# A change to a kernel

A Trainium2 kernel in Tile. Each change is traced through the code before it is run; then its result is given, and at the end why.

## The inputs

From the reference program:

~~~python
kernel_name = 'mk_gnn_ffn_d1_gnn_r8_7d8d88'
~~~

The reference program's inputs, by name, type and shape:

~~~text
x: float32 [1250, 512]
src: int32 [40000]
dst: int32 [40000]
L0_gnn_W1: float32 [512, 16]
L0_gnn_b1: float32 [16]
L0_gnn_W2: float32 [16, 512]
L0_gnn_b2: float32 [512]
L0_ffn_Wr: float32 [512, 8]
L0_ffn_br: float32 [8]
L0_ffn_W1: float32 [8, 512, 256]
L0_ffn_b1: float32 [8, 256]
L0_ffn_W2: float32 [8, 256, 512]
L0_ffn_b2: float32 [8, 512]
~~~

## The kernel

This version passes the check below.

~~~python
from contextlib import ExitStack
import concourse.bass as bass
import concourse.tile as tile
from concourse import mybir
from concourse.masks import make_identity
from concourse._compat import with_exitstack
F32 = mybir.dt.float32
F32R = mybir.dt.float32r
BF16 = mybir.dt.bfloat16
F16 = mybir.dt.float16
I32 = mybir.dt.int32
AF = mybir.ActivationFunctionType
ALU = mybir.AluOpType
AX = mybir.AxisListType
PSUM = bass.MemoryType.PSUM
DRAM = bass.MemoryType.DRAM
P = 125
NT = 10
N = P * NT
NCH = 320
BLOCKS = [(0, 128, 8), (128, 128, 12), (256, 64, 4)]
SPANS = [(0, 64, 6, 8), (64, 128, 8, 6), (128, 192, 10, 4), (192, 256, 12, 4), (256, 320, 4, 8)]
G = 16
ROFF = [0, 8, 20]
NREL = 24
PADL = 6
BW = 636
D = 512
KD = D // 128
F = 16
NE = 8
H = 256
EPS = 1e-5
LNC = [(0, 500), (500, 1000), (1000, 1250)]
C_R, C_W, C_M = F, F + NE, F + NE + F + 1
NA = C_M + 1
NS = 17
NS0 = 14
KZ = 65
KB = 32 + NE
NX = NA - C_R
DX = D + 2
NW = D + NX
@with_exitstack
def gnn_ffn_kernel(
    ctx: ExitStack,
    tc: tile.TileContext,
    x: bass.AP,
    xT: bass.AP,
    src: bass.AP,
    dst: bass.AP,
    g_w1: bass.AP,
    g_b1: bass.AP,
    g_w2: bass.AP,
    g_b2: bass.AP,
    f_wr: bass.AP,
    f_br: bass.AP,
    f_w1: bass.AP,
    f_b1: bass.AP,
    f_w2: bass.AP,
    f_b2: bass.AP,
    out: bass.AP,
):
    nc = tc.nc
    V = nc.vector
    A = nc.scalar
    MM = nc.tensor.matmul
    ctx.enter_context(tc.manual_schedule())
    ctx.enter_context(nc.allow_low_precision(reason="whole numbers, exact in their types"))
    const = ctx.enter_context(tc.tile_pool(name="const", bufs=1))
    dram = ctx.enter_context(tc.tile_pool(name="dram", bufs=1, space=DRAM))
    res = ctx.enter_context(tc.tile_pool(name="res", bufs=1))
    ps = ctx.enter_context(tc.tile_pool(name="ps", bufs=1, space=PSUM))
    rp = ctx.enter_context(tc.tile_pool(name="rp", bufs=1))
    build = ExitStack()
    Cp = build.enter_context(tc.tile_pool(name="Cp", bufs=1, side="right"))
    wk = build.enter_context(tc.tile_pool(name="wk", bufs=1, side="right"))
    edges = ExitStack()
    ed = edges.enter_context(tc.tile_pool(name="ed", bufs=1, side="right"))
    first = ExitStack()
    xp = first.enter_context(tc.tile_pool(name="xp", bufs=1))
    wtile = const.tile([128, 512], BF16, name="wtile")
    V.memset(wtile, 0.0)
    act0 = const.tile([128, 1], F32, name="act0")
    V.memset(act0, 1.0)
    A.activation(act0, act0, AF.Sqrt)
    def keep_warm(dest, n):
        for _ in range(n):
            MM(dest, wtile[:, :128], wtile[:, :dest.shape[1]], start=True, stop=True)
    pwarm = ps.tile([128, 512], F32, name="pwarm", tag="A", bufs=3)
    keep_warm(pwarm, 11)
    idx = {}
    for name, a in (("src", src), ("dst", dst)):
        idx[name] = const.tile([128, 3, P], I32, name=f"idx_{name}")
        nc.sync.dma_start(idx[name][:, 0:2, :],
                          a[64 * P:].rearrange("(b q p) -> q b p", b=2, p=P))
        nc.sync.dma_start(idx[name][:, 2, :], a[:128 * P].rearrange("(q p) -> q p", p=P))
    wa = const.tile([128, KD, NA], F32, name="wa")
    w17 = xp.tile([F + 1, D], F32, name="w17", tag="junk")
    nc.sync.dma_start(w17[:F], g_w2)
    nc.sync.dma_start(w17[F:], g_b2[None, :])
    nc.sync.dma_start(wa[:, :, :F], g_w1.rearrange("(k p) f -> p k f", p=128))
    nc.sync.dma_start(wa[:, :, C_R:C_W], f_wr.rearrange("(k p) e -> p k e", p=128))
    xs = res.tile([P, NT, D], F32, name="xs")
    xTs = xp.tile([128, KD, N], F32, name="xTs")
    for name, T0, T1 in (("T", 0, 1), ("x", 0, 1), ("T", 1, 2), ("x", 1, 2), ("T", 2, 3), ("x", 2, 5)):
        if name == "x":
            for p0, p1 in ((0, 112), (112, P)):
                nc.sync.dma_start(
                    xs[p0:p1, 2 * T0:2 * T1, :].rearrange("p (T j) d -> p T (j d)", j=2),
                    x.rearrange("(T p j) d -> p T (j d)", j=2, p=P)[p0:p1, T0:T1])
        else:
            n0, n1 = LNC[T0]
            nc.sync.dma_start(xTs[:, :, n0:n1], xT[:, :, n0:n1])
    w1 = res.tile([128, NE, KD, H], F32, name="w1")
    for e in range(NE):
        nc.sync.dma_start(w1[:, e], f_w1[e].rearrange("(k p) h -> p k h", p=128))
    ident = const.tile([128, 128], F32, name="ident")
    make_identity(nc, ident)
    identb = const.tile([128, 128], BF16, name="identb")
    A.copy(identb, ident)
    iota16 = ed.tile([128, 128, G], BF16, name="iota16")
    nc.gpsimd.iota(iota16, pattern=[[1, 128], [0, G]], base=0, channel_multiplier=0,
                   allow_small_or_imprecise_dtypes=True)
    ones512 = ed.tile([128, 128], F32, name="ones512")
    nc.gpsimd.memset(ones512, 1.0 / D)
    nc.gpsimd.memset(wa[:, :, C_M:], 1.0 / D)
    lim = const.tile([128, 3], F32, name="lim")
    nc.gpsimd.memset(lim[:64, 1:2], 9.0)
    nc.gpsimd.memset(lim[64:, 1:2], 11.0)
    nc.gpsimd.memset(lim[:64, 0:1], 5.0)
    nc.gpsimd.memset(lim[64:, 0:1], 7.0)
    nc.gpsimd.memset(lim[:64, 2:3], 3.0)
    nc.gpsimd.memset(lim[64:, 2:3], 8192.0)
    one = const.tile([128, 1], F32, name="one")
    nc.gpsimd.memset(one, 1.0)
    eps = const.tile([128, 1], F32, name="eps")
    nc.gpsimd.memset(eps, EPS)
    onesb = const.tile([128, 128], BF16, name="onesb")
    nc.gpsimd.memset(onesb, 1.0)
    iota_x = ed.tile([128, BW], F16, name="iota_x")
    nc.gpsimd.iota(iota_x, pattern=[[1, BW]], base=-PADL, channel_multiplier=0,
                   allow_small_or_imprecise_dtypes=True)
    iota_row = const.tile([128, 128], F32, name="iota_row")
    nc.gpsimd.iota(iota_row, pattern=[[1, 128]], base=0, channel_multiplier=0,
                   allow_small_or_imprecise_dtypes=True)
    iota_p = const.tile([128, 1], F32, name="iota_p")
    nc.gpsimd.iota(iota_p, pattern=[[0, 1]], base=0, channel_multiplier=1,
                   allow_small_or_imprecise_dtypes=True)
    iota_pi = const.tile([128, 1], I32, name="iota_pi")
    nc.gpsimd.iota(iota_pi, pattern=[[0, 1]], base=0, channel_multiplier=1)
    ta = const.tile([P, NT], F32, name="ta")
    nc.gpsimd.iota(ta.rearrange("p (T j) -> p T j", j=2), pattern=[[250, 5], [1, 2]], base=1,
                   channel_multiplier=2, allow_small_or_imprecise_dtypes=True)
    iota_s = const.tile([P, NS, NT], F32, name="iota_s")
    nc.gpsimd.iota(iota_s, pattern=[[1, NS], [0, NT]], base=0, channel_multiplier=0,
                   allow_small_or_imprecise_dtypes=True)
    gb1 = const.tile([P, F], F32, name="gb1")
    br = const.tile([P, NE], F32, name="br")
    wraw = xp.tile([KZ, NW], F32, name="wraw")
    fbr = xp.tile([KB, H + D], F32, name="fbr")
    nc.gpsimd.memset(wraw[:, :D], 0.0)
    nc.gpsimd.memset(fbr, 0.0)
    def late_loads():
        nc.sync.dma_start(gb1, g_b1[None, :].to_broadcast([P, F]))
        nc.sync.dma_start(br, f_br[None, :].to_broadcast([P, NE]))
        for i in range(3):
            nc.sync.dma_start(wraw[16 * i:16 * i + 16, :D], g_w2)
        for i in (48, 64):
            nc.sync.dma_start(wraw[i:i + 1, :D], g_b2[None, :])
        for i in (0, 32):
            nc.sync.dma_start(fbr[i:i + NE, :H], f_b1)
            nc.sync.dma_start(fbr[i:i + NE, H:], f_b2)
    isb = rp.tile([KB, 1], F32, name="isb")
    isi = rp.tile([KB, 1], I32, name="isi")
    reset = rp.tile([P, NE, NT], BF16, name="reset")
    reset_e = rp.tile([P, NT, NE], BF16, name="reset_e")
    tri = rp.tile([P, 128], BF16, name="tri")
    ones9 = rp.tile([128, NE + 1], F32, name="ones9")
    nti = rp.tile([128, NE + 1], I32, name="nti")
    wst = rp.tile([KZ, NW], F32R, name="wst")
    fb = rp.tile([KB, H + D], F32R, name="fb")
    z = rp.tile([P, NT, KZ], F32, name="z")
    def small_constants():
        V.tensor_scalar(isi, iota_pi[:KB], 31, None, op0=ALU.bitwise_and)
        V.tensor_scalar(tri, iota_row[:P], iota_p[:P], -1.0, op0=ALU.is_le, op1=ALU.mult)
        V.tensor_copy(isb, isi)
        V.memset(reset, 1.0)
        V.memset(reset_e, 1.0)
        V.memset(ones9, 1.0)
        V.memset(nti, 0)
        V.memset(reset[:, :, 0:1], 0.0)
        V.memset(reset_e[:, :, 0:1], 0.0)
        V.memset(z[:, :, 48:KZ], 0.0)
        V.memset(z[:, :, 48:KZ:16], 1.0)
        V.memset(a2[:, :, F:], 1.0)
    def weights_router():
        pwT = ps.tile([128, KD, KZ], F32, name="pwT", tag="m", bufs=3)
        for k in range(KD):
            nc.tensor.transpose(pwT[:, k, :], wraw[:, k * 128:(k + 1) * 128], ident[:KZ, :KZ])
        wT = xp.tile([128, KD, KZ], F32, name="wT")
        A.copy(wT, pwT)
        pwr = ps.tile([KZ, NX], F32, name="pwr", tag="m", bufs=3)
        for k in range(KD):
            MM(pwr, wT[:, k, :], wa[:, k, C_R:], start=(k == 0), stop=(k == KD - 1))
        A.copy(wraw[:, D:], pwr)
    def weights_parts():
        for w, raw, r0, r1 in ((wst, wraw, 32, 49), (fb, fbr, 32, KB)):
            A.copy(w, raw)
            V.tensor_sub(w[r0:r1], raw[r0:r1], w[r0:r1].bitcast(F32))
    def split_index(pool, i, name):
        half = pool.tile([128, 3, P], I32, name=f"half_{name}", tag=f"t0{name}")
        V.tensor_scalar(half, i, 1, None, op0=ALU.arith_shift_right)
        q = pool.tile([128, 3, P], I32, name=f"q_{name}", tag=f"t1{name}")
        V.tensor_scalar(q, half, 8389.0, None, op0=ALU.mult)
        par = pool.tile([128, 3, P], I32, name=f"par_{name}")
        V.tensor_scalar(par, i, 1, None, op0=ALU.bitwise_and)
        V.tensor_scalar(q, q, 20, None, op0=ALU.arith_shift_right)
        return half, q, par
    def index_lo(pool, half, q, name):
        lo = pool.tile([128, 3, P], BF16, name=f"lo_{name}")
        V.scalar_tensor_tensor(lo, q, -float(P), half, op0=ALU.mult, op1=ALU.add)
        return lo
    def index_hi(pool, q, par, name):
        hi = pool.tile([128, 3, P], BF16, name=f"hi_{name}")
        V.scalar_tensor_tensor(hi, q, 2.0, par, op0=ALU.mult, op1=ALU.add)
        return hi
    def by_edge(pool, v, name, dt):
        p_ = ps.tile([P, NCH], v.dtype, name=f"pe_{name}", tag="m", bufs=3)
        for b in range(3):
            m0, n, _ = BLOCKS[b]
            nc.tensor.transpose(p_[:, m0:m0 + n], v[:n, b, :],
                                (identb if v.dtype == BF16 else ident)[:n, :n])
        v_ = pool.tile([P, NCH], dt, name=f"e_{name}")
        A.copy(v_, p_)
        return v_
    def bc(v, n=F):
        return v[:, :, None].to_broadcast([P, NT, n])
    phc = res.tile([P, NT, NA], F32, name="phc")
    ss = res.tile([P, NT], F32, name="ss")
    a2 = res.tile([P, NT, F + 1], F32, name="a2")
    x1 = res.tile([P, 2, NT], F32, name="x1")
    r1 = res.tile([P, 2, NT], F32, name="r1")
    sc = res.tile([P, NT], F32, name="sc")
    dinv = r1[:, 0]
    dinv2 = res.tile([P, NT], F32, name="dinv2")
    b1d = res.tile([P, NT, F], F32, name="b1d")
    C = [Cp.tile([128, 10 * W, n], BF16, name=f"C{b}") for b, (m0, n, W) in enumerate(BLOCKS)]
    B = [Cp.tile([n, BW], BF16, name=f"B{b}") for b, (m0, n, W) in enumerate(BLOCKS)]
    cnt = [Cp.tile([n, W // 2, 2], BF16, name=f"cnt{b}") for b, (m0, n, W) in enumerate(BLOCKS)]
    flag = wk.tile([1, 1], I32, name="flag")
    half, q, par = split_index(ed, idx["src"], "f")
    lo = index_lo(ed, half, q, "f")
    e_lo = by_edge(ed, lo, "lo", BF16)
    dmin = ed.tile([128, 3], I32, name="dmin")
    V.tensor_reduce(dmin, idx["dst"], axis=AX.X, op=ALU.min)
    dm2 = ed.tile([128, 3], I32, name="dm2")
    V.tensor_scalar(dm2, dmin, 1, None, op0=ALU.arith_shift_right)
    nd20 = ed.tile([128, 3], F32, name="nd20")
    V.tensor_scalar(nd20, dm2, -20.0, None, op0=ALU.mult)
    hi = index_hi(ed, q, par, "f")
    rel10 = ed.tile([128, 3, P], BF16, name="rel10")
    for b in range(3):
        A.activation(rel10[:, b], idx["dst"][:, b], AF.Identity, scale=10.0, bias=nd20[:, b:b + 1])
    small_constants()
    cb = ed.tile([128, 3, P], BF16, name="cb")
    V.tensor_add(cb, rel10, hi)
    pw = ps.tile([128, KD, F + 1], F32, name="pw", tag="m", bufs=3)
    for k in range(KD):
        nc.tensor.transpose(pw[:, k, :], w17[:, k * 128:(k + 1) * 128], ident[:F + 1, :F + 1])
    e_cb = by_edge(ed, cb, "cb", BF16)
    A.copy(wa[:, :, C_W:C_M], pw)
    pc = ps.tile([128, C_M], F32, name="pc", tag="m", bufs=3)
    for k in range(KD):
        MM(pc, ones512, wa[:, k, :C_M], start=(k == 0), stop=(k == KD - 1))
    olo = [ed.tile([P, 128, G], BF16, name=f"olo{i}") for i in range(2)]
    ocb = [ed.tile([P, 120, G], BF16, name=f"ocb{i}") for i in range(2)]
    for i in range(2):
        nc.gpsimd.memset(olo[i][:, P:, :], 0.0)
    nc.gpsimd.memset(C[0][:, 60:80, 0:64], 0.0)
    nc.gpsimd.memset(C[1][:, 100:120, 0:64], 0.0)
    late_loads()
    groups = []
    for m0, m1, W, nb in SPANS:
        b = [i for i, (a, n, _) in enumerate(BLOCKS) if a <= m0 < a + n][0]
        groups += [(g, W, nb, b) for g in range(m0, m1, G)]
    chains = []
    def step(n):
        for _ in range(n):
            while chains:
                c = chains.pop(0)
                try:
                    next(c)
                except StopIteration:
                    continue
                chains.insert(min(2, len(chains)), c)
                break
    def onehots(i, n):
        g, W, nb, b = groups[i]
        V.tensor_tensor(olo[i % 2][:, :P, :], e_lo[:, None, g:g + G].to_broadcast([P, P, G]),
                        iota16[:P, :P, :], op=ALU.is_equal)
        step(n)
        V.tensor_tensor(ocb[i % 2][:, :10 * W, :],
                        e_cb[:, None, g:g + G].to_broadcast([P, 10 * W, G]),
                        iota16[:P, :10 * W, :], op=ALU.is_equal)
        step(n)
    def counts(i, warm=0):
        g, W, nb, b = groups[i]
        for s in range(0, G, nb):
            n = min(nb, G - s)
            pb = ps.tile([128, n, 10 * W], F32, name=f"pb{g}_{s}", tag="A", bufs=3)
            if s == 0:
                keep_warm(pb.rearrange("p c n -> p (c n)"), warm)
            for c in range(n):
                MM(pb[:, c, :], olo[i % 2][:, :, s + c], ocb[i % 2][:, :10 * W, s + c],
                   start=True, stop=True)
            mo = g + s - BLOCKS[b][0]
            A.copy(C[b][:, :10 * W, mo:mo + n], pb.rearrange("p c n -> p n c"))
    xw = wk.tile([NA, N], F32, name="xw")
    phs = {}
    nx0 = ed.tile([P, NT], F32, name="nx0")
    for t in range(0, NT, 2):
        nc.gpsimd.tensor_scalar(nx0[:, t:t + 2], xs[:, t:t + 2, 0], -1.0, None, op0=ALU.mult)
    def ln_w1(i):
        c, k = divmod(i, KD)
        n0, n1 = LNC[c]
        if k == 0:
            phs[c] = ps.tile([NA, 512], F32, name=f"ph{c}", tag="ph")
        MM(phs[c][:, :n1 - n0], wa[:, k, :], xTs[:, k, n0:n1], start=(k == 0), stop=(k == KD - 1))
        if k == KD - 1:
            A.copy(xw[:, n0:n1], phs[c][:, :n1 - n0])
    def ln_turn():
        pt = ps.tile([P, NT, NA], F32, name="pt", tag="pa")
        for t in range(NT):
            nc.tensor.transpose(pt[:, t, :], xw[:, t * P:t * P + P], ident[:NA, :NA])
        A.copy(phc, pt)
    junk = xp.tile([P, D], F32, name="junk", tag="junk")
    def ln_square(t):
        A.activation(junk, xs[:, t, :], AF.Square, bias=nx0[:, t:t + 1], accum_out=ss[:, t:t + 1])
    dm2f = ed.tile([128, 3], F32, name="dm2f")
    def count_rel(b, pcnt):
        m0, n, W = BLOCKS[b]
        ohr = ed.tile([P, W, n], BF16, name=f"ohr{b}", tag=("t0f", "ohr", "t1f")[b])
        V.tensor_tensor(
            ohr[:, :W, :n].rearrange("p w (g i) -> p w g i", i=G),
            e_rel[:, m0:m0 + n].rearrange("p (g i) -> p g i", i=G)[:, None].to_broadcast(
                [P, W, n // G, G]),
            iota16[:P, 0:10 * W:10, None, :].to_broadcast([P, W, n // G, G]), op=ALU.is_equal)
        for r in range(W):
            c = ROFF[b] + r
            MM(pcnt[:n, c:c + 1], ohr[:, r, :n], onesb[:P, :1], start=True, stop=True)
        A.copy(cnt[b].rearrange("p r j -> p (r j)"), pcnt[:n, ROFF[b]:ROFF[b] + W])
        V.tensor_scalar(B[b], iota_x[:n], dm2f[:n, b:b + 1], None, op0=ALU.is_equal)
    def window_ops(t):
        for b, (m0, n, W) in enumerate(BLOCKS):
            for r in range(W // 2):
                o = PADL + P * t - r
                yield b, r, B[b][:n, o:o + 128]
    def degree(pdeg, t):
        ops = list(window_ops(t))
        for i, (b, r, lhsT) in enumerate(ops):
            MM(pdeg[:, t, :], lhsT, cnt[b][:, r, :], start=(i == 0), stop=(i == len(ops) - 1))
    h3 = [wk.tile([P, NT, 3, F], BF16, name=f"h3_{i}") for i in range(2)]
    hf = wk.tile([P, NT, F], F32, name="hf")
    rest = wk.tile([P, NT, F], F32, name="rest")
    pa = {}
    JOBS = [(0, 0, 4), (0, 4, 8), (1, 0, 4), (1, 4, 8), (1, 8, 12), (2, 0, 4)]
    def first_parts(pdeg):
        V.tensor_scalar(x1[:, 0], pdeg[:P].rearrange("p t j -> p (t j)"), 1.0, None, op0=ALU.add)
        yield V.tensor_add(dm, phc[:, :, C_M], nx0)
        yield V.tensor_mul(dm, dm, dm)
        yield V.scalar_tensor_tensor(ss, dm, -float(D), ss, op0=ALU.mult, op1=ALU.add)
        V.tensor_scalar(x1[:, 1], ss, 1.0 / D, EPS, op0=ALU.mult, op1=ALU.add)
        yield A.activation(r1, x1, AF.Sqrt)
        yield
        yield V.reciprocal(r1, r1)
        yield V.tensor_mul(sc, r1[:, 0], r1[:, 1])
        V.tensor_mul(h3[0][:, :, 0, :], phc[:, :, :F], bc(sc))
        yield V.tensor_mul(hf, phc[:, :, :F], bc(sc))
        yield V.tensor_sub(rest, hf, h3[0][:, :, 0, :])
        yield V.tensor_copy(h3[0][:, :, 1, :], rest)
        yield V.tensor_sub(h3[0][:, :, 2, :], rest, h3[0][:, :, 1, :])
        yield V.tensor_mul(dinv2, dinv, dinv)
        yield V.tensor_mul(b1d, gb1[:, None, :].to_broadcast([P, NT, F]), bc(dinv))
    def window_sums(layer, q):
        b, r0, r1 = JOBS[q]
        n = BLOCKS[b][1]
        py = ps.tile([128, 10, 3, F], F32, name=f"py{layer}_{q}", tag="m", bufs=3)
        for r in range(r0, r1):
            for h in range(NT):
                MM(py[:n, r - r0].rearrange("p c f -> p (c f)"), C[b][:P, r * 10 + h, :],
                   h3[layer][:, h].rearrange("p c f -> p (c f)"), start=(h == 0),
                   stop=(h == NT - 1))
        return py
    def window_parts(layer, q, py):
        b, r0, r1 = JOBS[q]
        n, nr = BLOCKS[b][1], r1 - r0
        y = wk.tile([128, 4, F], F32, name=f"y{layer}_{q}", tag="y", bufs=4)
        y3 = wk.tile([128, 4, 3, F], BF16, name=f"y3{layer}_{q}", tag="y3", bufs=4)
        yield V.tensor_reduce(y[:n, :nr], py[:n, :nr].rearrange("p r c f -> p r f c"), axis=AX.X,
                              op=ALU.add)
        yield V.tensor_copy(y3[:n, :nr, 0, :], y[:n, :nr])
        yield V.tensor_sub(y[:n, :nr], y[:n, :nr], y3[:n, :nr, 0, :])
        yield V.tensor_copy(y3[:n, :nr, 1, :], y[:n, :nr])
        yield V.tensor_sub(y3[:n, :nr, 2, :], y[:n, :nr], y3[:n, :nr, 1, :])
        combine(layer, q, y3)
    def combine(layer, q, y3):
        b, r0, r1 = JOBS[q]
        n = BLOCKS[b][1]
        if q == 0:
            pa[layer] = ps.tile([128, 5, 2, 3, F], F32, name=f"pa{layer}", tag="pa")
        for r in range(r0, r1, 2):
            for t in range(5):
                o = PADL + P * t - r // 2
                MM(pa[layer][:, t].rearrange("p j c f -> p (j c f)"), B[b][:n, o:o + 128],
                   y3[:n, r - r0:r - r0 + 2].rearrange("p j c f -> p (j c f)"),
                   start=(q == 0 and r == r0 and t == 0), stop=False, skip_group_check=True)
    def loops(layer):
        MM(pa[layer].rearrange("p t j c f -> p (t j c f)"), identb[:P],
           h3[layer].rearrange("p t c f -> p (t c f)"), start=False, stop=True,
           skip_group_check=True)
        V.tensor_reduce(hf, pa[layer][:P].rearrange("p t j c f -> p (t j) f c"), axis=AX.X,
                        op=ALU.add)
    dd = dram.tile([N, DX], F32, name="dd")
    dm = ed.tile([P, NT], F32, name="dm")
    wid = ed.tile([128, 3], F32, name="wid")
    dmax = ed.tile([128, 3], F32, name="dmax")
    for i in range(len(groups)):
        onehots(i, 1 if i < 14 else 3)
        if i == 0:
            V.tensor_sub(wa[:, :, :C_M], wa[:, :, :C_M],
                         pc[:, None, :].to_broadcast([128, KD, C_M]))
        counts(i)
        if 1 <= i <= 6:
            ln_w1(2 * i - 2)
            ln_w1(2 * i - 1)
        for t in {1: (0,), 2: (1, 2), 3: (3, 4)}.get(i, (i + 1,) if 3 < i <= 8 else ()):
            ln_square(t)
        if i == 1:
            V.tensor_copy(dm2f, dm2)
            V.tensor_reduce(dmax, idx["dst"], axis=AX.X, op=ALU.max)
        if i == 2:
            e_rel = by_edge(ed, rel10, "rel", BF16)
            V.scalar_tensor_tensor(wid, dm2, -2.0, dmax, op0=ALU.mult, op1=ALU.add)
            pcnt = ps.tile([128, NREL], F32, name="pcnt", tag="m", bufs=3)
        if i in (3, 4, 5):
            count_rel(i - 3, pcnt)
        if i == 3:
            V.tensor_tensor(wid, wid, lim, op=ALU.is_gt)
            pv = ps.tile([1, 3], F32, name="pv", tag="m", bufs=3)
            MM(pv, one, wid, start=True, stop=True)
        if i == 5:
            V.tensor_reduce(flag, pv, axis=AX.X, op=ALU.max)
        if i == 7:
            ln_turn()
        if i == 6:
            pdeg = ps.tile([128, 5, 2], F32, name="pdeg", tag="m", bufs=3)
            for t in range(5):
                degree(pdeg, t)
        if i == 8:
            chains.append(first_parts(pdeg))
        if i == 9:
            weights_router()
        if i == 10:
            weights_parts()
        if i == 12:
            first.close()
            wp = ctx.enter_context(tc.tile_pool(name="wp", bufs=1, reuse_waits="tile"))
            w2 = wp.tile([128, NE, 2, D], F32R, name="w2")
            for e in range(NE):
                nc.sync.dma_start(w2[:, e].bitcast(F32),
                                  f_w2[e].rearrange("(m p) o -> p m o", p=128))
            nc.sync.dma_start(dd[:, :D], x)
        if 14 <= i:
            chains.append(window_parts(0, i - 14, window_sums(0, i - 14)))
    step(99)
    loops(0)
    pwarm = ps.tile([128, 512], F32, name="pwarm1", tag="A", bufs=3)
    keep_warm(pwarm, 13)
    edges.close()
    hp = ctx.enter_context(tc.tile_pool(name="hp", bufs=1, reuse_waits="tile"))
    w2h = hp.tile([128, NE, 2, D], F32R, name="w2h")
    for e in range(0, NE, 2):
        A.activation(w2h[:, e:e + 2], w2[:, e:e + 2].bitcast(F32), AF.Copy, scale=-1.0)
        nc.gpsimd.dma_start(w2[:, e:e + 2].bitcast(F32), w2h[:, e:e + 2].bitcast(F32),
                            accum_op=ALU.add)
    V.tensor_mul(hf, hf, bc(dinv2))
    V.tensor_add(hf, hf, b1d)
    V.tensor_scalar(h3[1][:, :, 0, :], hf, 0.0, None, op0=ALU.max)
    V.scalar_tensor_tensor(rest, hf, 0.0, h3[1][:, :, 0, :], op0=ALU.max, op1=ALU.subtract)
    V.tensor_copy(h3[1][:, :, 1, :], rest)
    V.tensor_sub(h3[1][:, :, 2, :], rest, h3[1][:, :, 1, :])
    for q in range(6):
        chains.append(window_parts(1, q, window_sums(1, q)))
        step(4)
    step(99)
    loops(1)
    V.tensor_mul(a2[:, :, :F], hf, bc(dinv))
    pwarm = ps.tile([128, 512], F32, name="pwarm2", tag="A", bufs=3)
    keep_warm(pwarm, 4)
    def general_path():
        with ExitStack() as gs:
            ga = gs.enter_context(tc.tile_pool(name="ga", bufs=1))
            gw = gs.enter_context(tc.tile_pool(name="gw", bufs=2))
            eg = {}
            for name in ("src", "dst"):
                half, q, par = split_index(ga, idx[name], f"g{name}")
                lo = index_lo(ga, half, q, f"g{name}")
                hi = index_hi(ga, q, par, f"g{name}")
                eg[name] = (by_edge(ga, lo, f"glo{name}", F32),
                            by_edge(ga, hi, f"ghi{name}", F32))
            def onehots(name, m, dt):
                lo, hi = eg[name]
                o = gw.tile([P, P], dt, name=f"o{name}{m}", tag=f"o{name}{dt}")
                V.tensor_scalar(o, iota_row[:P, :P], lo[:, m:m + 1], None, op0=ALU.is_equal)
                oh = gw.tile([P, NT], dt, name=f"oh{name}{m}", tag=f"oh{name}{dt}")
                V.tensor_scalar(oh, iota_row[:P, :NT], hi[:, m:m + 1], None, op0=ALU.is_equal)
                return o, oh
            pdeg = ps.tile([P, NT], F32, name="gpdeg", tag="ph")
            for m in range(NCH):
                o, oh = onehots("dst", m, BF16)
                MM(pdeg, o, oh, start=(m == 0), stop=(m == NCH - 1))
            gd = ga.tile([P, NT], F32, name="gd")
            V.tensor_scalar(gd, pdeg, 1.0, None, op0=ALU.add)
            A.activation(gd, gd, AF.Sqrt)
            V.reciprocal(gd, gd)
            V.tensor_mul(sc, gd, r1[:, 1])
            hs = ga.tile([P, NT, F], F32, name="ghs")
            V.tensor_mul(hs, phc[:, :, :F], bc(sc))
            h3 = ga.tile([P, NT, 3, F], BF16, name="gh3")
            rest = ga.tile([P, NT, F], F32, name="grest")
            for layer in range(2):
                V.tensor_copy(h3[:, :, 0, :], hs)
                V.tensor_sub(rest, hs, h3[:, :, 0, :])
                V.tensor_copy(h3[:, :, 1, :], rest)
                V.tensor_sub(h3[:, :, 2, :], rest, h3[:, :, 1, :])
                acc = ps.tile([P, NT, F], F32, name=f"gacc{layer}", tag="pa")
                for m in range(NCH):
                    o, oh = onehots("src", m, BF16)
                    pT = ps.tile([P, P], BF16, name=f"pT{layer}_{m}", tag="m", bufs=3)
                    nc.tensor.transpose(pT, o, identb[:P, :P])
                    oT = gw.tile([P, P], BF16, name=f"oT{layer}_{m}", tag="oT")
                    A.copy(oT, pT)
                    pg = ps.tile([P, NT, 3 * F], F32, name=f"pg{layer}_{m}", tag="A", bufs=3)
                    MM(pg.rearrange("p t f -> p (t f)"), oT, h3.rearrange("p t c f -> p (t c f)"),
                       start=True, stop=True)
                    pick = gw.tile([P, NT, 3 * F], F32, name=f"pick{layer}_{m}", tag="pick", bufs=1)
                    V.tensor_mul(pick, pg, bc(oh, 3 * F))
                    msg = gw.tile([P, F], F32, name=f"msg{layer}_{m}", tag="msg")
                    V.tensor_reduce(msg, pick.rearrange("p t (c f) -> p f c t", c=3), axis=AX.XY,
                                    op=ALU.add)
                    od, odh = onehots("dst", m, F32)
                    put = gw.tile([P, NT, F], F32, name=f"put{layer}_{m}", tag="put")
                    V.tensor_mul(put, bc(odh), msg[:, None, :].to_broadcast([P, NT, F]))
                    MM(acc.rearrange("p t f -> p (t f)"), od, put.rearrange("p t f -> p (t f)"),
                       start=(m == 0), stop=(m == NCH - 1))
                V.tensor_add(hs, acc, hs)
                V.tensor_mul(hs, hs, bc(gd))
                if layer == 0:
                    V.tensor_add(hs, hs, gb1[:, None, :].to_broadcast([P, NT, F]))
                    V.scalar_tensor_tensor(hs, hs, 0.0, bc(gd), op0=ALU.max, op1=ALU.mult)
            V.tensor_copy(a2[:, :, :F], hs)
    general = nc.values_load(flag[0:1, 0:1], min_val=0, max_val=128)
    build.close()
    with tc.If(general > 0):
        general_path()
    rt = ctx.enter_context(tc.tile_pool(name="rt", bufs=1, reuse_waits="tile"))
    MASK = -4096
    fp = ctx.enter_context(tc.tile_pool(name="fp", bufs=2, reuse_waits="tile"))
    iota_r = rt.tile([P, 128, NT], BF16, name="iota_r")
    nc.gpsimd.iota(iota_r, pattern=[[1, 128], [0, NT]], base=0, channel_multiplier=0,
                   allow_small_or_imprecise_dtypes=True)
    pwarm = ps.tile([128, 512], F32, name="pwarm3", tag="A", bufs=3)
    keep_warm(pwarm, 5)
    V.tensor_scalar(
        z[:, :, :64].rearrange("p t (i f) -> p t i f", f=32)[:, :, :, :F].bitcast(I32),
        a2[:, :, None, :F].to_broadcast([P, NT, 2, F]).bitcast(I32), MASK, None,
        op0=ALU.bitwise_and)
    V.tensor_sub(z[:, :, F:32], a2[:, :, :F], z[:, :, :F])
    zT = rt.tile([KZ, NT, P], F32R, name="zT")
    pax = ps.tile([P, NT, NX], F32, name="pax", tag="pa")
    for t0 in range(0, NT, 4):
        n = min(4, NT - t0)
        pz = ps.tile([KZ, 4, P], F32, name=f"pzT{t0}", tag="m", bufs=3)
        for i in range(n):
            nc.tensor.transpose(pz[:, i, :], z[:, t0 + i, :], ident[:P, :P])
        (V.tensor_copy if t0 == 4 else A.copy)(zT[:, t0:t0 + n, :], pz[:, :n, :])
    def add_d(t, engine):
        po = ps.tile([P, D], F32, name=f"pz{t}", tag="A", bufs=3)
        MM(po, zT[:, t, :], wst[:, :D], start=True, stop=True)
        (A.copy if engine is A else V.tensor_copy)(xs[:, t, :], po)
        if t % 2:
            nc.gpsimd.dma_start(
                dd[125 * (t - 1):125 * (t + 1), :D].rearrange("(p j) d -> p j d", j=2),
                xs[:, t - 1:t + 1, :], accum_op=ALU.add)
    add_d(0, V)
    add_d(1, A)
    for t in range(NT):
        MM(pax[:, t, :], zT[:, t, :], wst[:, D:], start=True, stop=True)
    add_d(2, V)
    add_d(3, A)
    st = rt.tile([P, NT, 2], F32, name="st")
    qf = rt.tile([P, NT, F + 2], F32, name="qf")
    V.tensor_copy(qf[:, :, F + 1], ss)
    V.scalar_tensor_tensor(qf[:, :, :F + 1], phc[:, :, C_W:C_M], 2.0, pax[:, :, NE:NE + F + 1],
                           op0=ALU.mult, op1=ALU.add)
    lg = rt.tile([P, NT, NE], F32, name="lg")
    V.tensor_add(lg, pax[:, :, :NE], phc[:, :, C_R:C_W])
    V.tensor_mul(qf[:, :, :F + 1], qf[:, :, :F + 1], a2)
    V.tensor_add(st[:, :, 0], pax[:, :, NX - 1], phc[:, :, C_M])
    sd = rt.tile([P, NT], F32, name="sd")
    V.tensor_reduce(sd, qf, axis=AX.X, op=ALU.add)
    A.activation(sd, sd, AF.Sqrt, scale=1.0 / D, bias=eps[:P])
    add_d(4, A)
    V.reciprocal(st[:, :, 1], sd)
    for j in range(2):
        nc.sync.dma_start(dd[:, D:].rearrange("(T p j) d -> j p T d", p=P, j=2)[j],
                          st.rearrange("p (T j) d -> j p T d", j=2)[j])
    for t in range(5, NT):
        add_d(t, A)
    bs = rt.tile([P, NT, NE], F32, name="bs")
    V.tensor_mul(bs, br[:, None, :].to_broadcast([P, NT, NE]), bc(sd, NE))
    V.tensor_add(lg, lg, bs)
    best = rt.tile([P, NT], F32, name="best")
    V.tensor_reduce(best, lg, axis=AX.X, op=ALU.max)
    key = rt.tile([P, NT, NE], F32, name="key")
    V.tensor_tensor(key, lg, bc(best, NE), op=ALU.is_equal)
    seen = rt.tile([P, NT, NE], F32, name="seen")
    V.tensor_tensor_scan(seen.rearrange("p t e -> p (t e)"),
                         reset_e.rearrange("p t e -> p (t e)"),
                         key.rearrange("p t e -> p (t e)"), 0.0, op0=ALU.mult, op1=ALU.add)
    mask = rt.tile([P, NE, NT], BF16, name="mask")
    V.scalar_tensor_tensor(mask.rearrange("p e t -> p t e"), seen, 1.0, key, op0=ALU.is_equal,
                           op1=ALU.mult)
    run = rt.tile([P, NE, NT], BF16, name="run")
    V.tensor_tensor_scan(run.rearrange("p e t -> p (e t)"), reset.rearrange("p e t -> p (e t)"),
                         mask.rearrange("p e t -> p (e t)"), 0.0, op0=ALU.mult, op1=ALU.add)
    pn = ps.tile([128, NE], F32, name="pn", tag="m", bufs=3)
    MM(pn, onesb[:P], run[:, :, NT - 1], start=True, stop=True)
    prk = ps.tile([128, NE, NT], F32, name="prk", tag="m", bufs=3)
    MM(prk.rearrange("p e t -> p (e t)"), onesb[:P], run.rearrange("p e t -> p (e t)"),
       start=True, stop=False)
    MM(prk.rearrange("p e t -> p (e t)"), tri, mask.rearrange("p e t -> p (e t)"),
       start=False, stop=True)
    V.tensor_scalar(nti[:, 1:], pn, 63.5, 1.0 / 128, op0=ALU.add, op1=ALU.mult)
    base = rt.tile([128, NE + 1], F32, name="base")
    V.tensor_tensor_scan(base, ones9, nti, 0.0, op0=ALU.mult, op1=ALU.add)
    slot = rt.tile([P, NE, NT], F32, name="slot")
    V.scalar_tensor_tensor(slot, base[:P, :NE, None].to_broadcast([P, NE, NT]), 128.0, prk[:P],
                           op0=ALU.mult, op1=ALU.add)
    ge = rt.tile([128, NS, NE], F32, name="ge")
    V.tensor_tensor(ge, iota_row[:, :NS, None].to_broadcast([128, NS, NE]),
                    base[:, None, 1:].to_broadcast([128, NS, NE]), op=ALU.is_ge)
    V.tensor_mul(slot, slot, mask)
    ej = rt.tile([128, NS], F32, name="ej")
    V.tensor_reduce(ej, ge, axis=AX.X, op=ALU.add)
    sl = rt.tile([P, NT], F32, name="sl")
    V.tensor_reduce(sl, slot.rearrange("p e t -> p t e"), axis=AX.X, op=ALU.add)
    sli = rt.tile([P, NT], I32, name="sli")
    V.tensor_scalar(sli, sl, -63.5, 1.0 / 128, op0=ALU.add, op1=ALU.mult)
    slb = rt.tile([P, NT], BF16, name="slb")
    V.scalar_tensor_tensor(slb, sli, -128.0, sl, op0=ALU.mult, op1=ALU.add)
    oht = rt.tile([P, NS, NT], F32, name="oht")
    V.tensor_tensor(oht, sli[:, None, :].to_broadcast([P, NS, NT]), iota_s, op=ALU.is_equal)
    ohr = rt.tile([P, 128, NT], F16, name="ohr")
    V.tensor_tensor(ohr, slb[:, None, :].to_broadcast([P, 128, NT]), iota_r, op=ALU.is_equal)
    tv = rt.tile([P, NS, NT], F16, name="tv")
    V.tensor_mul(tv, oht, ta[:, None, :].to_broadcast([P, NS, NT]))
    ptk = ps.tile([128, NS], F32, name="ptk", tag="m", bufs=3)
    for t in range(NT):
        MM(ptk, ohr[:, :, t], tv[:, :, t], start=(t == 0), stop=(t == NT - 1))
    pwarm = ps.tile([128, 512], F32, name="pwarm4", tag="A", bufs=3)
    keep_warm(pwarm, 16)
    gix = rt.tile([128, NS], I32, name="gix")
    V.tensor_scalar(gix, ptk, -1.0, 0.0, op0=ALU.add, op1=ALU.max)
    V.tensor_scalar(ej, ej, float(NE - 1), None, op0=ALU.min)
    eji = rt.tile([1, NS + 3], I32, name="eji")
    V.tensor_copy(eji[:, :NS], ej[0:1])
    V.tensor_copy(eji[:, NS:NS + 1], base[0:1, NE:])
    bsel = rt.tile([KB, NS, 128], F32R, name="bsel")
    bs0 = rt.tile([KB, NS], F32, name="bs0")
    V.tensor_scalar(bs0, ej[:KB], isb, None, op0=ALU.is_equal)
    A.copy(bsel, bs0[:, :, None].to_broadcast([KB, NS, 128]))
    emp = rt.tile([128, NS], F32, name="emp")
    V.tensor_scalar(emp, ptk, 0.0, 8192.0, op0=ALU.is_equal, op1=ALU.mult)
    six = rt.tile([128, NS], I32, name="six")
    V.scalar_tensor_tensor(six, ptk, -1.0, emp, op0=ALU.add, op1=ALU.add)
    scatters = []
    S = {}
    def gather(j):
        S["xg", j] = fp.tile([128, DX], F32, name=f"xg{j}", tag="xg", bufs=6)
        nc.gpsimd.indirect_dma_start(
            out=S["xg", j], out_offset=None, in_=dd,
            in_offset=bass.IndirectOffsetOnAxis(ap=gix[:, j:j + 1], axis=0))
    def norm(j):
        xg = S["xg", j]
        S["xn", j] = fp.tile([128, D], F32, name=f"xn{j}", tag="xn", bufs=3)
        V.tensor_scalar(S["xn", j], xg[:, :D], xg[:, D:D + 1], xg[:, D + 1:], op0=ALU.subtract,
                        op1=ALU.mult)
    def turn_x(j):
        pt = ps.tile([128, KD, 128], F32, name=f"pt{j}", tag="A", bufs=3)
        for k in range(KD):
            nc.tensor.transpose(pt[:, k, :], S["xn", j][:, k * 128:(k + 1) * 128], ident)
        S["xnT", j] = fp.tile([128, KD, 128], F32, name=f"xnT{j}", tag="xnT")
        A.copy(S["xnT", j], pt)
    def layer1(j):
        S["e", j] = e = nc.tensor.value_load(eji[0:1, j:j + 1], min_val=0, max_val=NE - 1)
        p1 = ps.tile([128, H], F32, name=f"p1{j}", tag="m", bufs=3)
        MM(p1, bsel[:, j, :], fb[:, :H], start=True, stop=False)
        for k in range(KD):
            MM(p1, S["xnT", j][:, k, :], w1[:, bass.ds(e, 1), k, :], start=False,
               stop=(k == KD - 1))
        S["h", j] = fp.tile([128, H], F32, name=f"h{j}", tag="h")
        A.activation(S["h", j], p1, AF.Relu)
    def turn_h(j):
        p_ = ps.tile([128, 2, 128], F32, name=f"ph{j}", tag="m", bufs=3)
        for m in range(2):
            nc.tensor.transpose(p_[:, m, :], S["h", j][:, m * 128:(m + 1) * 128], ident)
        S["hT", j] = hT = fp.tile([128, 3, 2, 128], F32R, name=f"hT{j}", tag="hT")
        A.copy(hT[:, 0], p_)
        A.activation(hT[:, 1], p_, AF.Copy, scale=-1.0)
        V.tensor_sub(hT[:, 2], hT[:, 0].bitcast(F32), p_)
    def layer2(j):
        p2 = ps.tile([128, D], F32, name=f"p2{j}", tag="A", bufs=3)
        MM(p2, bsel[:, j, :], fb[:, H:], start=True, stop=False)
        hT = S["hT", j]
        for m in range(2):
            for i, w in ((0, w2), (1, w2h), (2, w2h)):
                MM(p2, hT[:, i, m, :], w[:, bass.ds(S["e", j], 1), m, :], start=False,
                   stop=(m == 1 and i == 2))
        ot = fp.tile([128, D], F32, name=f"ot{j}", tag="ot", bufs=3)
        V.tensor_add(ot, S["xg", j][:, :D], p2)
        s_ = nc.gpsimd.indirect_dma_start(
            out=out, out_offset=bass.IndirectOffsetOnAxis(ap=six[:, j:j + 1], axis=0),
            in_=ot, in_offset=None, bounds_check=N - 1, oob_is_err=False)
        for o in scatters:
            tc.declare_no_dep(s_.ins, o.ins, reason="rows of other tokens")
        scatters.append(s_)
    def ffn(j0, j1):
        def on(f, j):
            if j0 <= j < j1:
                f(j)
        for j in range(j0 - 4, j1):
            on(gather, j + 4)
            on(norm, j + 3)
            on(turn_x, j + 2)
            on(turn_h, j)
            on(layer1, j + 1)
            on(layer2, j)
    ffn(0, NS0)
    more = nc.values_load(eji[0:1, NS:NS + 1], min_val=0, max_val=NS)
    with tc.If(more > NS0):
        ffn(NS0, NS)
_INS = [
    "x", "xT", "src", "dst", "L0_gnn_W1", "L0_gnn_b1", "L0_gnn_W2", "L0_gnn_b2", "L0_ffn_Wr",
    "L0_ffn_br", "L0_ffn_W1", "L0_ffn_b1", "L0_ffn_W2", "L0_ffn_b2",
]
def kernel(**inputs):
    import numpy as np
    import concourse.bacc as bacc
    from concourse.bass_utils import run_bass_kernel_spmd
    nc = bacc.Bacc("TRN2", target_bir_lowering=False, num_devices=1)
    x = np.asarray(inputs["x"]).reshape(5, P, 2, KD, 128)
    inputs = dict(inputs, xT=x.transpose(4, 3, 0, 2, 1).reshape(128, KD, NT * P))
    arrays, args = {}, []
    for name in _INS:
        a = np.ascontiguousarray(inputs[name])
        arrays[f"in_{name}"] = a
        args.append(nc.dram_tensor(f"in_{name}", a.shape, mybir.dt.from_np(a.dtype),
                                   kind="ExternalInput").ap())
    out = nc.dram_tensor("out", (N, D), F32, kind="ExternalOutput").ap()
    with tile.TileContext(nc) as tc:
        gnn_ffn_kernel(tc, *args, out)
    r = run_bass_kernel_spmd(nc, [arrays], core_ids=[0])
    return r.results[0]["out"]
~~~

## The check

Each version is built for the chip and then run in the instruction-level simulator with its race detector on. The run must end, and the outputs must be finite and agree with the reference within bounds. A version can fail by a data race, a semaphore race, a deadlock, NaN or inf, wrong values, a read of memory that it has not written, or a refusal by the build. The simulator fills memory that was never written with NaN and refuses most reads of bytes that still belong to an earlier tile. Tile gives a tile its slot at its first write; tiles of one tag take their slots in the order in which the code first writes them, while other ready work may be reordered; a deadlock over slots is found when the kernel is built. The race detector takes semaphore waits and drains, with what follows from them, as order. Queue order serves between TensorE's matmuls and transposes, except in the row-tile case below; on another engine it does not order a compute instruction's write after an earlier compute instruction's read, whatever the distance. It also counts as data races, when nothing orders them, two engines on one PSUM bank and 32-partition quadrant, reads included; two matmuls from different row tiles of one tiling mode into one bank and quadrant; and two Pool instructions in which different Q7 cores both read or both write the same 16 partitions, the cores being counted from each operand's start partition. A wait on an engine's compute instruction covers its earlier compute instructions. Most reads of SBUF or PSUM bytes last written under another tensor's name are refused, padding included.

## Change 1, to the kernel above

~~~diff
--- before.py
+++ after.py
@@ -204,10 +204,12 @@
         for k in range(KD):
             MM(pwr, wT[:, k, :], wa[:, k, C_R:], start=(k == 0), stop=(k == KD - 1))
         A.copy(wraw[:, D:], pwr)
-    def weights_parts():
-        for w, raw, r0, r1 in ((wst, wraw, 32, 49), (fb, fbr, 32, KB)):
-            A.copy(w, raw)
-            V.tensor_sub(w[r0:r1], raw[r0:r1], w[r0:r1].bitcast(F32))
+    def weights_high():
+        A.copy(wst, wraw)
+        A.copy(fb, fbr)
+    def weights_low():
+        for w, raw, r1 in ((wst, wraw, 49), (fb, fbr, KB)):
+            V.tensor_sub(w[32:r1], raw[32:r1], w[32:r1].bitcast(F32))
     def split_index(pool, i, name):
         half = pool.tile([128, 3, P], I32, name=f"half_{name}", tag=f"t0{name}")
         V.tensor_scalar(half, i, 1, None, op0=ALU.arith_shift_right)
@@ -268,6 +270,7 @@
     pw = ps.tile([128, KD, F + 1], F32, name="pw", tag="m", bufs=3)
     for k in range(KD):
         nc.tensor.transpose(pw[:, k, :], w17[:, k * 128:(k + 1) * 128], ident[:F + 1, :F + 1])
+    keep_warm(pwarm, 10)
     e_cb = by_edge(ed, cb, "cb", BF16)
     A.copy(wa[:, :, C_W:C_M], pw)
     pc = ps.tile([128, C_M], F32, name="pc", tag="m", bufs=3)
@@ -425,12 +428,16 @@
     dm = ed.tile([P, NT], F32, name="dm")
     wid = ed.tile([128, 3], F32, name="wid")
     dmax = ed.tile([128, 3], F32, name="dmax")
+    e_rel = by_edge(ed, rel10, "rel", BF16)
+    sums = {}
     for i in range(len(groups)):
-        onehots(i, 1 if i < 14 else 3)
+        onehots(i, 1 if i < 15 else 3)
         if i == 0:
             V.tensor_sub(wa[:, :, :C_M], wa[:, :, :C_M],
                          pc[:, None, :].to_broadcast([128, KD, C_M]))
-        counts(i)
+        if i == 7:
+            ln_turn()
+        counts(i, 1 if 7 <= i else 0)
         if 1 <= i <= 6:
             ln_w1(2 * i - 2)
             ln_w1(2 * i - 1)
@@ -440,7 +447,6 @@
             V.tensor_copy(dm2f, dm2)
             V.tensor_reduce(dmax, idx["dst"], axis=AX.X, op=ALU.max)
         if i == 2:
-            e_rel = by_edge(ed, rel10, "rel", BF16)
             V.scalar_tensor_tensor(wid, dm2, -2.0, dmax, op0=ALU.mult, op1=ALU.add)
             pcnt = ps.tile([128, NREL], F32, name="pcnt", tag="m", bufs=3)
         if i in (3, 4, 5):
@@ -451,8 +457,6 @@
             MM(pv, one, wid, start=True, stop=True)
         if i == 5:
             V.tensor_reduce(flag, pv, axis=AX.X, op=ALU.max)
-        if i == 7:
-            ln_turn()
         if i == 6:
             pdeg = ps.tile([128, 5, 2], F32, name="pdeg", tag="m", bufs=3)
             for t in range(5):
@@ -462,8 +466,9 @@
         if i == 9:
             weights_router()
         if i == 10:
-            weights_parts()
+            weights_high()
         if i == 12:
+            weights_low()
             first.close()
             wp = ctx.enter_context(tc.tile_pool(name="wp", bufs=1, reuse_waits="tile"))
             w2 = wp.tile([128, NE, 2, D], F32R, name="w2")
@@ -471,8 +476,13 @@
                 nc.sync.dma_start(w2[:, e].bitcast(F32),
                                   f_w2[e].rearrange("(m p) o -> p m o", p=128))
             nc.sync.dma_start(dd[:, :D], x)
-        if 14 <= i:
-            chains.append(window_parts(0, i - 14, window_sums(0, i - 14)))
+        for q, py in sums.items():
+            chains.append(window_parts(0, q, py))
+        sums.clear()
+        q = {13: 0, 14: 1, 15: 2, 16: 3, 17: 4, 19: 5}.get(i)
+        if q is not None:
+            sums[q] = window_sums(0, q)
+    chains.append(window_parts(0, 5, sums[5]))
     step(99)
     loops(0)
     pwarm = ps.tile([128, 512], F32, name="pwarm1", tag="A", bufs=3)
~~~

### Trace

1. The diff, hunk by hunk.
 - `weights_parts` becomes `weights_high` (ACT copies into `wst`, `fb`) and `weights_low` (DVE subtractions on partitions 32 to 49 and 32 to 40).
 - `keep_warm(pwarm, 10)` is added after the `pw` transposes: PSUM tag "A".
 - `e_rel = by_edge(...)` moves from i == 2 to before the loop: PSUM tag "m", tile `e_rel` in `ed`.
 - `sums` is new. The step count 3 starts at i = 15, not 14.
 - `ln_turn()` moves before `counts(7)`: PSUM tag "pa", `xw`, `phc`.
 - `counts(i, 1 if 7 <= i else 0)` adds one warm matmul into `pb`.
 - `weights_low()` runs at i == 12, before `first.close()`.
 - `window_sums` runs at i = 13, 14, 15, 16, 17, 19. `window_parts` is chained one trip later, and q = 5 after the loop.

2. Weights. Do the `wraw` and `fbr` reads outlive pool `xp`? `weights_router` at i = 9 writes `wraw[:, D:]`, `weights_high` at 10 reads it, and `weights_low` at 12 is traced before `first.close()`. The `xp` tiles are still live. `wst[32:49]` is read as F32 after the ACT copy, as before, with both SBUF inputs starting at partition 32. The cross-engine dependency is one that Tile tracks. Nothing but `weights_low` reads `wst` or `fb` before `add_d(0)`. Closed.

3. Early warm matmuls. `pwarm` holds the first slot of "A". The first `pb` is written only in `counts(0)`, after the added ten, so `pwarm` is still the owner. All are TensorE writes with K = 128 into its own bank, and no one reads it. Closed.

4. `e_rel` moved. The first tiles of tag "m" are now pe_lo, pw, pe_cb, pc, pe_rel. pw's reader `A.copy(wa[:, :, C_W:C_M], pw)` precedes pe_rel in program order. The next ones, pcnt and pv, are first written at i = 3, after the `tensor_sub` on pc at i = 0. `rel10` is filled by three activations before `cb`. No cycle is found, and `count_rel(0)` at i = 3 comes later.

5. `ln_turn` before `counts(7)`. `ln_w1` takes indices 0 to 11 over i = 1 to 6. Index 11 is chunk 2, k = 3, and its `A.copy` writes `xw[:, 1000:1250]` at i = 6. All of `xw` is therefore written before the transposes at i = 7. `phc` is first needed by the chain appended at i = 8. Closed.

6. Warm matmul in `counts`. Is the width legal? For i = 7 the shape is n = 6, 10W = 80, so 480. For i = 8 to 11 it is 4 × 100 = 400. For i = 12 to 15 it is 4 × 120 = 480. For i = 16 to 19 it is 8 × 40 = 320. All are at most 512 fp32, so one bank, and `wtile` has 512 columns. The following matmuls with `start=True` overwrite every column, and TensorE writes land in issue order, as the Trainium skill's PSUM page states. `wtile` was memset. Closed.

7. Are the `C` inputs of the earlier sums complete? Groups 0 to 7 fill block 0, 8 to 15 block 1, 16 to 19 block 2. q = 0, 1 (block 0) run at 13 and 14. q = 2 (block 1) runs at i = 15 after `counts(15)`. q = 3, 4 follow, and q = 5 (block 2) runs after `counts(19)`. The count matrices are ready each time.

8. Is the other operand, `h3[0]`, complete at i = 13? Its only writers are in `first_parts`, a generator advanced by `step`. It is appended at i == 8, after the `onehots(8)` of that trip. `onehots(i, 1)` calls `step(1)` twice, and the chain is alone, so each step is one `next`.
 Work per `next`:
 1: `x1[:, 0]` and the `dm` add.
 2: `dm` squared.
 3: `ss`.
 4: `x1[:, 1]` and Sqrt.
 5: the bare `yield`.
 6: reciprocal.
 7: `sc`.
 8: `h3[0][:, :, 0, :]` and `hf`.
 9: `rest`.
 10: `V.tensor_copy(h3[0][:, :, 1, :], rest)`.
 11: `V.tensor_sub(h3[0][:, :, 2, :], rest, h3[0][:, :, 1, :])`.
 12: `dinv2`.
 13: `b1d`.

9. Steps taken: i = 9 gives 1, 2; i = 10 gives 3, 4; i = 11 gives 5, 6; i = 12 gives 7, 8; i = 13 gives 9, 10. Then, in the same trip, `q = {13: 0, ...}.get(i)` yields 0 and `window_sums(0, 0)` is traced. Its rhs is `h3[layer][:, h].rearrange("p c f -> p (c f)")`, all 48 columns for h = 0 to 9, c = 2 included. The eleventh `next` comes only in `onehots(14, 1)`.
 Before the change, the first sum ran at i = 14 after 10 + 6 available steps, so part 2 existed.

10. Does something else fill those bytes? `h3` tiles are made in `wk` with bufs=1 under their own names. There is no memset on them, and `small_constants` touches `z`, `a2` and others but not `h3`. `wk` is opened before `ed` and is not a reused region of a closed pool. Could Tile delay the matmul until the later subtraction? Dependencies come from access history in trace order, so the subtraction at i = 14 becomes a write after this read, not a source for it. `manual_schedule` is also set. The matmul reads 10 × 16 BF16 elements per partition that have never been written, on every schedule.

11. Consequence: the c = 2 columns of `py0_0` would rest on never-written bytes, and `window_parts(0, 0)` would reduce over c into `y`. The third part therefore cannot drop out as negligible. q = 1 at i = 14 comes after steps 11 and 12, so it reads complete data.

12. Slots of "m" around the delayed chains. At i = 15 py_1 has its chain appended before py_2 is traced, and the step counts grow to six per trip from 15. At most three `py` are outstanding near there. By i = 16 the first two chains have had 6 steps besides the remaining first_parts ones, and the reduce that frees `py` is each chain's first `next`. No slot cycle is found.

13. Weighing: the weights split, `e_rel`, `ln_turn` and the warm matmuls close. The early `window_sums(0, 0)` is certain to read the unwritten third part of `h3_0`, one `next` too soon. The forecast is a read of never-written memory.

Verdict before the run: it reads memory that it has not written, or goes out of bounds (chance of passing: 4 in 100).

### Result

The version read memory that it had not written, or went out of bounds.

~~~text
RuntimeError: Attempt to read data for sbuf tensor h3_0_299 (id: 81) accessed memory that's partially uninitialized
~~~

## Trying a fix

Steps 8 to 10 found it: the message's `h3_0_299` is `h3[0]`, whose part c = 2 waits for the eleventh `next` while `window_sums(0, 0)` at i = 13 has ten. Joining parts 1 and 2 in the tenth `next` keeps the earlier sum.

~~~diff
--- before.py
+++ after.py
@@ -382,5 +382,5 @@
         yield V.tensor_mul(hf, phc[:, :, :F], bc(sc))
         yield V.tensor_sub(rest, hf, h3[0][:, :, 0, :])
-        yield V.tensor_copy(h3[0][:, :, 1, :], rest)
+        V.tensor_copy(h3[0][:, :, 1, :], rest)
         yield V.tensor_sub(h3[0][:, :, 2, :], rest, h3[0][:, :, 1, :])
         yield V.tensor_mul(dinv2, dinv, dinv)
~~~

The second step of `onehots(13, 1)` now writes parts 1 and 2, so every column is traced before the sum; `dinv2` and `b1d` follow at i = 14. No tile or byte is added. Each window chain then finishes in the six steps of its next trip, so tag "m" with three slots frees in time: py0_3 follows the reduce of py0_0. What remains is a fault elsewhere in the regrouped code that this early stop hid. Chance of passing: 90 in 100.

The patched version passed the check.

The run confirms the cure: all of `h3[0]` is written before its first sum, and no second fault shows; the patched version was not run on a chip. The earlier sums stay; only the yield between the copy that writes part 1 and the subtraction that writes part 2 is lost. Raising the step count from i = 13 would also trace the eleventh `next` before the first sum; it was not run. "Each window chain then finishes in the six steps of its next trip" is false for q = 5: `step(99)` finishes it.

## Why change 1 failed

Code order decides, by Tile's rule: dependencies come from the traced accesses, so a write traced later cannot feed an earlier read. Before the change the first sums came in trip 14, after ten steps plus two `step(3)` calls, which covered the eleventh `next`. A chip would be harmed too (not run): the matmuls would add whatever SBUF held, and nothing in the code clears those bytes.

The trace in hindsight. The forecast was right, by the true cause. Steps 8 and 9 decided it, and step 10 rightly found no other writer. Step 12 is false: "By i = 16 the first two chains have had 6 steps besides the remaining first_parts ones". In the failing version the six steps of `onehots(15)` give one to `first_parts` and five to the q = 0 chain; in the patched version the first five serve the q = 0 chain and finish it. In both, the q = 1 chain is appended later in that trip and has had none before trip 16. The slots still close, since py 3 needs only the q = 0 reduce. The patched version settles the doubts over tag "m", the moved `e_rel` and the split weights under this check, as parts of one run and not each alone.

To carry over. When a consumer moves to an earlier trip of a loop that advances a generator by fixed steps, count the `next` calls made before it, and compare with the one that writes the last part it reads.
